# A change to a kernel

A Trainium2 kernel in raw Bass. Each change is traced through the code before it is run; then its result is given, and at the end why.

## The inputs

From the reference program:

~~~python
kernel_name = 'mk_audio_tower_d1_tok_audfeat256_r4_bad35e'
~~~

The reference program's inputs, by name, type and shape:

~~~text
x: float32 [64, 4, 256]
L0_tok_W1: float32 [64, 4]
L0_tok_b1: float32 [64]
L0_tok_W2: float32 [64, 64]
L0_tok_b2: float32 [64]
L0_tok_W3: float32 [64, 4]
L0_tok_b3: float32 [64]
L0_tok_W4: float32 [64, 64]
L0_tok_b4: float32 [64]
L0_attn_Wq: float32 [64, 64]
L0_attn_bq: float32 [64]
L0_attn_Wk: float32 [64, 64]
L0_attn_bk: float32 [64]
L0_attn_Wv: float32 [64, 64]
L0_attn_bv: float32 [64]
L0_attn_Wg: float32 [64, 192]
L0_attn_bg: float32 [192]
L0_attn_input_bias: float32 [64]
L0_attn_norm_scale: float32 [64]
L0_ffn_Wr: float32 [64, 8]
L0_ffn_br: float32 [8]
L0_ffn_W1: float32 [8, 64, 64]
L0_ffn_b1: float32 [8, 64]
L0_ffn_g1: float32 [8, 64]
L0_ffn_be1: float32 [8, 64]
L0_ffn_m1: float32 [8, 64]
L0_ffn_v1: float32 [8, 64]
L0_ffn_W2: float32 [8, 64, 64]
L0_ffn_b2: float32 [8, 64]
L0_ffn_g2: float32 [8, 64]
L0_ffn_be2: float32 [8, 64]
L0_ffn_m2: float32 [8, 64]
L0_ffn_v2: float32 [8, 64]
L0_ffn_Wo: float32 [8, 64, 64]
L0_ffn_bo: float32 [8, 64]
~~~

## The kernel

This version passes the check below. Parts that the changes do not touch are left out, as marked.

~~~python
from contextlib import ExitStack
import concourse.bass as bass
from concourse import mybir
F32 = mybir.dt.float32
ALU = mybir.AluOpType
ACT = mybir.ActivationFunctionType
AX_X = mybir.AxisListType.X
P = 128
D = 64
T = 256
NB = 64
GB = 8
SB = GB // 2
G = NB // GB
PC = SB * T
HC = PC // 2
C = 128
REF = 0.45
E = 8
LN_EXP, LN, EXP_TANH = "natural_log_exp_and_others", "natural_log", "exp_and_others"
EP = E // 2
UW = T + 1
FC = 512
NFC = NB // 2 * T // FC
TOK_EPS, RMS_EPS, BN_EPS = 1e-5, 1e-8, 1e-3
ROWS = ["tok_b1", "tok_b2", "tok_b3", "tok_b4", "bq", "bk", "bv", "bgi", "bgf", "bgo", "input_bias", "norm_scale"]
BN_ROWS = ["b1", "g1", "be1", "m1", "v1", "b2", "g2", "be2", "m2", "v2"]
NM, NV, NBN = 4, len(ROWS), len(BN_ROWS) * EP
SCORE_BANK = (0, 1, 2, 3, 0, 1, 0, 1)
JS = (2, 3, 0, 1)
JS_LAST = (2, 0, 3, 1)
WIDEST = -140.0
N_WARM = 14
RMS_SCALE = 2.0 ** 40
def build(nc, x, tok_W1, tok_b1, tok_W2, tok_b2, tok_W3, tok_b3, tok_W4, tok_b4, Wq, bq, Wk, bk, Wv, bv,
          Wg, bg, input_bias, norm_scale, Wr, br, W1, b1, g1, be1, m1, v1, W2, b2, g2, be2, m2, v2, Wo, bo, out):
    with ExitStack() as ctx:
        def sb(name, shape):
            return ctx.enter_context(nc.sbuf_tensor(name, shape, F32))
        def sem(name):
            return ctx.enter_context(nc.semaphore(name))
# ... lines 42 to 44 left out
        sum_mat = sb("sum_mat", [P, P])
        causal = sb("causal", [P, 3 * C])
# ... lines 47 to 61 left out
        HH = sb("HH", [P, NB // 2 * T])
# ... lines 63 to 65 left out
        X = sb("X", [4, GB * T])
        A = sb("A", [P, GB * T])
        CT = sb("CT", [P, PC])
        Z = sb("Z", [P, GB * T])
        U = sb("U", [P, GB * UW])
        UF = sb("UF", [P, GB * UW])
        SQ = sb("SQ", [P, PC])
        XC_IS = sb("XC_IS", [P, PC])
        RS_FS = sb("RS_FS", [P, PC])
        LF_UT = sb("LF_UT", [P, PC])
        LI = sb("LI", [P, PC])
        K_NN = sb("K_NN", [P, PC])
        KZ = sb("KZ", [P, 2, PC])
        Q = sb("Q", [P, PC])
        V = sb("V", [P, PC])
        EO = sb("EO", [P, PC])
        M = sb("M", [P, SB * UW])
        NC_ = sb("NC_", [P, PC])
        HR = sb("HR", [P, PC])
        AT = sb("AT", [P, GB, 3 * C])
        ends = sb("ends", [P, GB])
        lam = sb("lam", [P, GB])
        SQL = sb("SQL", [P, PC])
        RSL = sb("RSL", [P, PC])
        zeros = sb("zeros", [P, C])
        side = sb("side", [P, 2])
        wide_f = sb("wide_f", [P, 2])
        wide_i = ctx.enter_context(nc.sbuf_tensor("wide_i", [1, 1], mybir.dt.int32))
        sel = RSL[:, HC:HC + P]
# ... lines 95 to 99 left out
        w4_raw = RSL[0:D, P:2 * P]
        H1 = [A[:, 0:1024].rearrange("p (s c) -> p s c", s=2), A[:, 1024:2048].rearrange("p (s c) -> p s c", s=2)]
        H2 = [Z[:, 0:1024].rearrange("p (s c) -> p s c", s=2), Z[:, 1024:2048].rearrange("p (s c) -> p s c", s=2)]
        H2_AHEAD = [CT[:, :], Z[:, 1024:2048], U[:, 0:1024], KZ[:, 0, :], KZ[:, 1, :], RS_FS[:, :], Z[:, 0:1024]]
        H2_AHEAD = [v.rearrange("p (s c) -> p s c", s=2) for v in H2_AHEAD]
        WM = AT[:, 0:4, 0:T]
        BOW = LF_UT[:, 0:T]
        wb = K_NN[:, :].rearrange("p (t c) -> p t c", t=2)
        wn = M[:, 0:16].rearrange("p (t e) -> p t e", t=2)
        wx = M[:, 16:32].rearrange("p (t e) -> p t e", t=2)
        wmx, wsm, wrc = M[:, 32:34], M[:, 34:36], M[:, 36:38]
        wt = Q[0:E, 0:T]
        R1 = [SQ[:, 0:512], SQ[:, 512:1024]]
        RES = [XC_IS[:, 0:512], XC_IS[:, 512:1024]]
        OUTT = [V[:, 512 * f:512 * f + 512].rearrange("p (s n c) -> p s n c", s=2, n=2) for f in range(2)]
        TB = [ctx.enter_context(nc.psum_tensor(f"TB{j}", [P, 512], F32)) for j in range(4)]
        QB = [ctx.enter_context(nc.psum_tensor(f"QB{j}", [P, 512], F32)) for j in range(4)]
# ... lines 117 to 123 left out
        half = [slice(0, D), slice(D, P)]
        def hs(h):
            return slice(HC * h, HC * h + HC)
        def tc(j):
            return slice(512 * j, 512 * j + 512)
        def rowsof(ap, c=T):
            return ap.rearrange("p (n c) -> p n c", c=c)
        def hh(a, h):
            return HH[:, bass.ds(a * PC + HC * h, HC)]
        def xn2(a, h):
            return XN2[:, bass.ds(a * PC + HC * h, HC)]
        def col(name):
            i = ROWS.index(name)
            return cols[:, i:i + 1]
        def bn_cols(name):
            i = NV + BN_ROWS.index(name) * EP
            return cols[:, i:i + EP]
# ... lines 141 to 148 left out
        id_ready = sem("id_ready")
        mask_ready = sem("mask_ready")
        mats = sem("mats")
        side_ready = sem("side_ready")
        setup_mm = sem("setup_mm")
        setup_out = sem("setup_out")
        derived = sem("derived")
# ... lines 156 to 158 left out
        s = {n: sem(n) for n in (
            "ac_mm", "a_out", "c_out", "u0_out", "mix_relu", "mix_mm", "mix_add", "uf_out", "fin_mm", "fin_add", "h1_out",
            "lnc_mm", "sq_out", "xc_out", "var_mm", "rs_ln", "rs_out", "xn_out",
            "proj_mm", "f_out", "i_out", "k_out", "q_out", "v_out", "o_out", "kz_out",
            "f_abs", "f_exp", "f_log", "lf_out", "li_out", "m_out", "t1_out", "lf2_out", "lg_out",
            "o_abs", "o_exp", "o_log", "sp_out", "ee_out", "et_out",
            "fs_out", "is_out", "nc_out", "ends_out", "nd_out", "ar_out", "eu_out", "u_out", "lam_in", "lam_out",
# ... lines 166 to 173 left out
        def after(engine, semaphore, count):
            if not isinstance(count, int) or count > 0:
                engine.wait_ge(semaphore, count)
# ... lines 177 to 179 left out
        REC = 7
        ahead = {n: sem("ahead_" + n) for n in ("l1_mm", "h1", "l2_mm", "h2")}
        def settle(engine, it, mix, att, late):
            if mix:
                engine.wait_ge(s["feat_out"], SB * it)
            if att:
                engine.wait_ge(s["h1_out"], 2 * it)
            if late:
                engine.wait_ge(s["o_h"], 2 * it - 2)
# ... lines 189 to 202 left out
        N_AHEAD = 2 * EP - 1
        N_MIX, N_ATT, N_FFN, N_BN = NM + 5, 18, 11, len(BN_ROWS)
        def load_rows(engine, name, v):
            i, n = ROWS.index(name), 3 if v is bg else 1
            dst, loaded = (mix_rows[i:i + n, :], mix_loaded) if i < NM else (att_rows[i - NM:i - NM + n, :], att_loaded)
            engine.dma_start(dst.rearrange("a (t d) -> a t d", t=2),
                             v.rearrange("(a t d) -> a t d", a=n, t=1).to_broadcast([n, 2, D]))\
                .then_inc(loaded, 16)
        block = ctx.enter_context(nc.Block())
        @block.sync
        def _(sp):
            def load_x(g):
                return sp.dma_start(X[:, :].rearrange("d (b l) -> d b l", l=T),
                                    x[bass.ds(g * GB, GB)].rearrange("b d l -> d b l"))
            with nc.allow_non_contiguous_dma(reason="weights of 64 x 4"):
                sp.dma_start(wac[:, 0:D], tok_W1.rearrange("o d -> d o")).then_inc(mix_loaded, 16)
                sp.dma_start(wac[:, D:P], tok_W3.rearrange("o d -> d o")).then_inc(mix_loaded, 16)
            for n, v in (("tok_b1", tok_b1), ("tok_b2", tok_b2), ("tok_b3", tok_b3), ("tok_b4", tok_b4)):
                load_rows(sp, n, v)
            load_x(0).then_inc(x_in, 16)
            sp.wait_ge(mix_loaded, 16 * N_MIX)
            sp.wait_ge(w_cleared, 2)
            for i, w in enumerate((Wg[:, D:2 * D], Wg[:, 0:D], Wk, Wq, Wv, Wg[:, 2 * D:3 * D])):
                for h in range(2):
                    sp.dma_start(wproj[half[h], i, D * h:D * h + D], w).then_inc(att_loaded, 16)
            for n, v in (("bq", bq), ("bk", bk), ("bv", bv), ("bgi", bg), ("input_bias", input_bias),
                         ("norm_scale", norm_scale)):
                load_rows(sp, n, v)
            with sp.Fori(1, G) as g:
                sp.wait_ge(s["ac_mm"], 4 * g)
                load_x(g).then_inc(x_in, 16)
            sp.wait_ge(wide_ready, 1)
            wide = sp.value_load(wide_i[:, :], min_val=0, max_val=1)
            with sp.If(wide != 0):
                with sp.Fori(0, G) as g:
                    sp.wait_ge(s["ac_mm"], 4 * (g + G))
                    load_x(g).then_inc(x_in, 16)
            ov = out.rearrange("(g s f n) (p r) d -> g s f p n (r d)", g=G, s=2, f=2, n=2, r=2)
            with sp.Fori(0, G) as g:
                for f in range(2):
                    for k in range(2):
                        sp.wait_ge(b["tr_out"], 4 * g + 2 * f + k + 1)
                        sp.dma_start(ov[bass.ds(g, 1), k, f].rearrange("a p n c -> (a p) n c"),
                                     OUTT[f][:, k]).then_inc(stored[f], 16)
            for f in range(2):
                sp.wait_ge(stored[f], 16 * 2 * G)
        @block.gpsimd
        def _(pool):
# ... lines 251 to 260 left out
            nc.gpsimd.memset(M3[:, :, 0:1], 0.0).then_inc(cleared, 1)
            nc.gpsimd.memset(feat[:, :], 0.0).then_inc(cleared, 1)
            nc.gpsimd.memset(zeros[:, :], 0.0).then_inc(cleared, 1)
            nc.gpsimd.memset(ones_row[:, :], 1.0).then_inc(cleared, 1)
            nc.gpsimd.memset(causal[:, :], 1.0).then_inc(mask_ready, 1)
            pool.wait_ge(mask_ready, 1)
            for c in (0, 2):
# ... lines 268 to 276 left out
            for h in range(2):
                pool.dma_start(fw1[half[h], h, :, :].rearrange("d p (e h) -> d (p e) h", e=2),
                               W1.rearrange("e d h -> d e h")).then_inc(ffn_loaded, 16)
                pool.dma_start(fw2[half[h], :, D * h:D * h + D], w2v[h]).then_inc(ffn_loaded, 16)
                pool.dma_start(fwo[half[h], :, :], wov[h]).then_inc(ffn_loaded, 16)
                pool.dma_start(wr[half[h], :], Wr).then_inc(ffn_loaded, 16)
                pool.dma_start(bo_w[:, D * h:D * h + D], bo).then_inc(ffn_loaded, 16)
            pool.dma_start(br_row[:, :], br.rearrange("(a e) -> a e", a=1)).then_inc(ffn_loaded, 16)
            pool.wait_ge(cleared, 6)
            pool.wait_ge(side_ready, 4)
            def turn(it, att, late, plain=False):
                a, l = it - 1, it - 2
                gl = l - G if plain else l
                if plain:
                    settle(pool, it, False, att, late)
                if att:
                    pool.wait_ge(s["k_out"], 2 * a + 2)
                    if not plain:
                        pool.wait_ge(s["at_mm"], GB * a)
                    for k in range(2):
                        nc.gpsimd.tensor_tensor(KZ[:, k, :], K_NN[:, :], side[:, k:k + 1].to_broadcast([P, PC]),
                                                ALU.mult).then_inc(s["kz_out"], 1)
                if late:
                    for h in range(2):
                        pool.wait_ge(s["rr_out"], 2 * l + h + 1)
                        nc.gpsimd.tensor_tensor(RSL[:, hs(h)], HR[:, hs(h)], RSL[:, hs(h)], ALU.mult)\
                            .then_inc(s["y_out"], 1)
                if att:
                    pool.wait_ge(s["m_out"], SB * a + SB)
                    nc.gpsimd.tensor_tensor(rowsof(LF_UT[:, :]), rowsof(LF_UT[:, :]), M3[:, :, 0:T], ALU.add)\
                        .then_inc(s["t1_out"], 1)
                    pool.wait_ge(s["t1_out"], a + 1)
                    nc.gpsimd.tensor_tensor(rowsof(LF_UT[:, :]), rowsof(LF_UT[:, :]), M3[:, :, 1:UW], ALU.subtract)\
                        .then_inc(s["lf2_out"], 1)
                    nc.gpsimd.tensor_tensor(rowsof(LI[:, :]), rowsof(LI[:, :]), M3[:, :, 1:UW], ALU.subtract)\
                        .then_inc(s["lg_out"], 1)
                    pool.wait_ge(s["is_out"], a + 1)
                    pool.wait_ge(s["nd_out"], a + 1)
                    nc.gpsimd.tensor_tensor(LI[:, :], LI[:, :], NC_[:, :], ALU.add).then_inc(s["ar_out"], 1)
                    nc.gpsimd.tensor_tensor(XC_IS[:, :], XC_IS[:, :], K_NN[:, :], ALU.mult).then_inc(s["ik_out"], 1)
                    for h in range(2):
                        pool.wait_ge(s["eu_out"], a + 1)
                        pool.wait_ge(s["v_out"], 2 * a + h + 1)
                        nc.gpsimd.tensor_tensor(V[:, hs(h)], V[:, hs(h)], LI[:, hs(h)], ALU.mult)\
                            .then_inc(s["u_out"], 1)
                    for h in range(2):
                        pool.wait_ge(s["nn_out"], SB * a + 2 * h + 2)
                        nc.gpsimd.tensor_tensor(K_NN[:, hs(h)], K_NN[:, hs(h)], Q[:, hs(h)], ALU.mult)\
                            .then_inc(s["nq_out"], 1)
                    pool.wait_ge(s["sp_out"], a + 1)
                    nc.gpsimd.tensor_tensor(EO[:, :], EO[:, :], NC_[:, :], ALU.add).then_inc(s["ee_out"], 1)
                if late:
                    for n in range(SB):
                        pool.wait_ge(s["xn2_out"], 2 * l + n // 2 + 1)
                        pool.wait_ge(s["feat_out"], SB * l + n)
                        nc.gpsimd.tensor_tensor(feat[:, :], feat[:, :], XN2[:, bass.ds(gl * PC + T * n, T)], ALU.add)\
                            .then_inc(s["feat_out"], 1)
# ... lines 334 to 338 left out
            def plain_turn(it, mix, att, late, plain):
                if att or late:
                    turn(it, att, late, plain)
            def clear_feat():
                pool.wait_ge(s["feat_out"], SB * G)
                pool.wait_ge(ahead["h2"], 2 * N_AHEAD)
                nc.gpsimd.memset(feat[:, :], 0.0).then_inc(feat_cleared, 1)
                nc.gpsimd.memset(U3[:, :, 0:1], 0.0).then_inc(feat_cleared, 1)
                pool.wait_ge(feat_cleared, 2)
            plain_pass(pool, plain_turn, clear_feat)
            pool.wait_ge(b["bo_out"], 1)
            def residual(g):
                for f in range(2):
                    after(pool, b["res"], 2 * g - 1 + f)
                    nc.gpsimd.tensor_tensor(rowsof(R1[f]), rowsof(hh(g, f)),
                                            BOW.unsqueeze(1).to_broadcast([P, 2, T]), ALU.add).then_inc(b["res_a"], 1)
# ... lines 355 to 358 left out
        def _(act):
# ... lines 360 to 366 left out
            def inputs(it, js):
                for i in js:
                    j = JS[i]
                    act.wait_ge(s["ac_mm"], 4 * it + i + 1)
                    nc.scalar.activation(A3[half[0], 2 * j:2 * j + 2, :], rowsof(TB[j][half[0], :]), ACT.Identity,
                                         bias=a_bias[half[0], :]).then_inc(s["a_out"], 1)
                    nc.scalar.activation(A3[half[1], 2 * j:2 * j + 2, ::-1], rowsof(TB[j][half[0], :]), ACT.Identity,
                                         bias=a_bias[half[0], :]).then_inc(s["a_out"], 1)
            def relu(it, k, js):
                for i in js:
                    j = JS[i]
                    act.wait_ge(s["mix_add"], 28 * it + 4 * k + i + 1)
                    nc.scalar.activation(U3[:, 2 * j:2 * j + 2, 1:UW], Z3[:, 2 * j:2 * j + 2, :], ACT.Relu)\
                        .then_inc(s["mix_relu"], 1)
            def last_relu(it, js):
                for i in js:
                    j = JS_LAST[i]
                    act.wait_ge(s["mix_add"], 28 * it + 24 + i + 1)
                    nc.scalar.activation(UF3[half[0], 2 * j:2 * j + 2, 1:T], Z3[half[0], 2 * j:2 * j + 2, 0:T - 1],
                                         ACT.Relu).then_inc(s["uf_out"], 1)
                    nc.scalar.activation(UF3[half[1], 2 * j:2 * j + 2, 0:T - 1],
                                         Z3[half[1], 2 * j:2 * j + 2, T - 2::-1], ACT.Relu).then_inc(s["uf_out"], 1)
            def ahead_step(i, done=0):
                if i < N_AHEAD:
                    for k in range(2):
                        act.wait_ge(ahead["l1_mm"], 2 * (done + i) + k + 1)
                        nc.scalar.activation(H1[i % 2][:, k, :], TB[k][:, :], ACT.Relu,
                                             bias=bn_t[:, 0, i % EP:i % EP + 1],
                                             scale=bn_s[:, 0, i % EP:i % EP + 1]).then_inc(ahead["h1"], 1)
                if i > 0:
                    j = i - 1
                    for k in range(2):
                        act.wait_ge(ahead["l2_mm"], 2 * (done + j) + k + 1)
                        nc.scalar.activation(H2_AHEAD[j][:, k, :], TB[2 + k][:, :], ACT.Relu,
                                             bias=bn_t[:, 1, j % EP:j % EP + 1],
                                             scale=bn_s[:, 1, j % EP:j % EP + 1]).then_inc(ahead["h2"], 1)
            def turn(it, mix, att, late, plain=False):
# ... lines 404 to 509 left out
                if att:
                    act.wait_ge(s["lf_out"], a + 1)
                    act.wait_ge(s["o_out"], 2 * a + 2)
                    nc.scalar.activation(SQ[:, :], EO[:, :], ACT.Abs).then_inc(s["o_abs"], 1)
                    act.wait_ge(s["o_abs"], a + 1)
# ... lines 515 to 528 left out
                        nc.scalar.activation(RSL[:, hs(h)], RSL[:, hs(h)], ACT.Exp, scale=-0.5)\
                            .then_inc(s["rs2_out"], 1)
                if last:
                    ahead_step(4)
                if mix:
                    last_relu(it, (0, 1))
                if att and not plain:
# ... lines 536 to 540 left out
                if att:
                    for h in range(2):
                        act.wait_ge(s["den_mm"], 2 * a + h + 1)
                        nc.scalar.activation(K_NN[:, hs(h)], QB[2 + h][:, :], ACT.Square).then_inc(s["den_sq"], 1)
                if att and not plain:
                    act.wait_ge(s["lam_out"], a + 1)
                    for n in range(SB):
                        act.wait_ge(s["av_mm"], SB * a + n + 1)
                        nc.scalar.activation(SQ[:, C * n:C * n + C], QB[n][:, C:2 * C], ACT.Identity,
                                             scale=lam[:, 2 * n:2 * n + 1]).then_inc(s["tmp_out"], 1)
# ... lines 551 to 577 left out
            def h1(g, t):
                for k in range(2):
                    act.wait_ge(b["l1_mm"], 16 * g + 2 * t + k + 1)
                    count = 1 + 2 * N_AHEAD if isinstance(g, int) and k == 0 else 1
                    nc.scalar.activation(H1[t % 2][:, k, :], TB[k][:, :], ACT.Relu, bias=bn_t[:, 0, t % EP:t % EP + 1],
                                         scale=bn_s[:, 0, t % EP:t % EP + 1]).then_inc(b["h1"], count)
            def h2(g, t):
                for k in range(2):
                    act.wait_ge(b["l2_mm"], 16 * g + 2 * t + k + 1)
                    nc.scalar.activation(H2[t % 2][:, k, :], TB[2 + k][:, :], ACT.Relu,
                                         bias=bn_t[:, 1, t % EP:t % EP + 1],
                                         scale=bn_s[:, 1, t % EP:t % EP + 1]).then_inc(b["h2"], 1)
            def experts(g):
                for t in range(2 * EP):
                    h1(g, t)
                    h2(g, t - 1)
# ... lines 594 to 598 left out
        def _(pe):
# ... lines 600 to 608 left out
            def inputs(it, js):
                for j in js:
                    pe.matmul(TB[j][:, :], wac[:, :], X[:, tc(j)], start=True, stop=True).then_inc(s["ac_mm"], 1)
            def layer(it, k, js):
                for j in js:
                    if k == 0:
                        pe.wait_ge(s["u0_out"], 4 * it + JS.index(j) + 1)
                    else:
                        pe.wait_ge(s["mix_relu"], 24 * it + 4 * (k - 1) + JS.index(j) + 1)
                    pe.matmul(TB[j][:, :], w2T[:, :], U3[:, 2 * j:2 * j + 2, 0:T], start=True, stop=True)\
                        .then_inc(s["mix_mm"], 1)
            def project(a, l, p, late):
                freed = (None, "rs_ln", "f_out", "i_out", "k_out", "q_out")[p]
                for h in range(2):
                    if p == 0:
                        pe.wait_ge(s["xn_out"], 2 * a + h + 1)
                        if late:
                            pe.wait_ge(s["rms_add"], 2 * l + h + 1)
                    else:
                        pe.wait_ge(s[freed], 2 * a + h + 1)
                    pe.matmul(QB[2 - 2 * (p % 2) + h][:, :], wproj[:, p, :], XC_IS[:, hs(h)], start=True, stop=True)\
                        .then_inc(s["proj_mm"], 1)
            def scores(a, bs):
                for bb in bs:
                    k, n = bb // SB, bb % SB
                    bank = QB[SCORE_BANK[bb]]
                    if bb < 2:
                        pe.wait_ge(s["o_out"], 2 * a + bb + 1)
                    elif bb < 4:
                        pe.wait_ge(s["v_out"], 2 * a + bb - 1)
                    elif bb < 6:
                        pe.wait_ge(s["at_out"], GB * a + bb - 3)
                    else:
                        pe.wait_ge(s["at_out"], GB * a + bb - 1)
                    pe.matmul(bank[:, 0:T], KZ[:, k, T * n:T * n + C], Q[:, T * n:T * n + T], start=True, stop=True)
                    pe.matmul(bank[:, T:T + C], KZ[:, k, T * n + C:T * n + T], Q[:, T * n + C:T * n + T],
                              start=True, stop=True).then_inc(s["at_mm"], 1)
            def values(a, n):
                pe.wait_ge(s["at_out"], GB * a + GB)
                pe.wait_ge(s["ut_out"], 2 * a + min(n + 1, 2))
                if n >= 2:
                    pe.wait_ge(s["den_sq"], 2 * a + n - 1)
                for c, w in ((0, T), (1, C)):
                    for k in range(2):
                        mm = pe.matmul(QB[n][half[k], T * c:T * c + w],
                                       LF_UT[:, C * (2 * n + c) + D * k:C * (2 * n + c) + D * k + D],
                                       AT[:, SB * k + n, T * c:T * c + w], start=True, stop=True)
                mm.then_inc(s["av_mm"], 1)
            def final(it, h):
                pe.wait_ge(s["uf_out"], 8 * it + 4 * h + 4)
                for k in range(2):
                    n = SB * k + 2 * h
                    mm = pe.matmul(TB[h][half[k], :], w4T[:, :], UF3[:, n:n + 2, 0:T], start=True, stop=True)
                mm.then_inc(s["fin_mm"], 1)
            def ahead_step(i, done=0):
                for k in range(2):
                    if i < N_AHEAD:
                        if done + i > 0:
                            pe.wait_ge(ahead["h1"], 2 * (done + i))
                        pe.matmul(TB[k][:, :], fw1[:, k, i % EP, :], xn2(0, i // EP), start=True, stop=True)\
                            .then_inc(ahead["l1_mm"], 1)
                for k in range(2):
                    if i > 0:
                        j = i - 1
                        pe.wait_ge(ahead["h1"], 2 * (done + j) + k + 1)
                        if done + j > 0:
                            pe.wait_ge(ahead["h2"], 2 * (done + j))
                        pe.matmul(TB[2 + k][:, :], fw2[:, j % EP, :], H1[j % 2][:, k, :], start=True, stop=True)\
                            .then_inc(ahead["l2_mm"], 1)
            def turn(it, mix, att, late, plain=False):
# ... lines 679 to 730 left out
                if mix:
                    layer(it, 3, JS)
                if att and not plain:
                    pe.wait_ge(s["kz_out"], 2 * a + 2)
                    pe.wait_ge(s["q_out"], 2 * a + 2)
                    scores(a, range(0, 4))
                if last_late:
                    ahead_step(6)
                if mix:
                    layer(it, 4, JS)
                if late:
                    for h in range(2):
                        if att:
                            pe.wait_ge(s["at_out"], GB * a + 3 + h)
                        else:
                            pe.wait_ge(s["rms_add"], 2 * l + h + 1)
                        pe.wait_ge(s["h2_out"], 2 * l + h + 1)
                        pe.matmul(QB[2 + h][:, :], center_mat[:, :], hh(gl, h), start=True, stop=True)\
                            .then_inc(s["l2c_mm"], 1)
                if att and not plain:
                    scores(a, range(4, 6))
                if last:
                    ahead_step(3)
                if mix:
                    layer(it, 5, JS)
                if att and not plain:
                    scores(a, range(6, 8))
                if late:
                    for h in range(2):
                        pe.wait_ge(s["sq2_out"], 2 * l + h + 1)
# ... lines 761 to 767 left out
                if att and not plain:
                    for h in range(2):
                        pe.wait_ge(s["u_out"], 2 * a + h + 1)
                        pe.wait_ge(s["at_out"], GB * a + 6 + h + 1)
                        for c in range(4):
                            mm = pe.transpose(QB[h][:, C * c:C * c + C], V[:, HC * h + C * c:HC * h + C * c + C],
                                              ident[:, :])
                        mm.then_inc(s["ut_mm"], 1)
                if att:
                    for h in range(2):
                        pe.wait_ge(s["nq_out"], 2 * a + h + 1)
                        if late:
                            pe.wait_ge(s["rs2_ln"], 2 * l + h + 1)
                        if plain:
                            pe.wait_ge(s["v_out"], 2 * a + h + 1)
                        pe.matmul(QB[2 + h][:, :], sum_mat[:, :], K_NN[:, hs(h)], start=True, stop=True)\
                            .then_inc(s["den_mm"], 1)
                if att and plain:
                    for h in range(2):
                        with pe.Fori(0, D) as j:
                            J = (ga * 2 + h) * D + j
                            pe.wait_ge(s["kz_out"], 2 * a + 2)
                            pe.wait_ge(s["o_out"], 2 * a + 2)
                            pe.wait_ge(rec, J * REC + 2)
                            for k in range(2):
                                pe.matmul(QB[0][:, :], sel, KZ[:, k, hs(h)], start=(k == 0), stop=(k == 1))
                            pe.matmul(QB[1][:, :], sel, Q[:, hs(h)], start=True, stop=True).then_inc(bcast_mm, 1)
                for n in range(SB):
                    if att and not plain:
# ... lines 797 to 816 left out
            def wait_cleared():
                pe.wait_ge(feat_cleared, 2)
# ... lines 819 to 839 left out
            def l1(g, t):
                for k in range(2):
                    if not isinstance(g, int):
                        pe.wait_ge(b["h1"], 16 * g + 2 * t)
                    count = 1 + 2 * N_AHEAD if isinstance(g, int) and k == 0 else 1
                    pe.matmul(TB[k][:, :], fw1[:, k, t % EP, :], xn2(g, t // EP), start=True, stop=True)\
                        .then_inc(b["l1_mm"], count)
            def l2(g, t):
                for k in range(2):
                    pe.wait_ge(b["h1"], 16 * g + 2 * t + k + 1)
                    pe.wait_ge(b["h2"], 16 * g + 2 * t)
                    pe.matmul(TB[2 + k][:, :], fw2[:, t % EP, :], H1[t % 2][:, k, :], start=True, stop=True)\
                        .then_inc(b["l2_mm"], 1)
            def l3(g, t):
                f, p = t // EP % 2, t % EP
                if p == 0:
                    after(pe, b["res"], 2 * g - 1 + f)
                pe.wait_ge(b["hw"], 16 * g + 2 * t + 2)
                src = H2_AHEAD[t] if isinstance(g, int) and g == 0 and t < N_AHEAD else H2[t % 2]
                for k in range(2):
                    mm = pe.matmul(QB[f][half[k], :], fwo[:, p, :], src[:, k, :],
                                   start=(p == 0), stop=(p == EP - 1))
                if p == EP - 1:
                    mm.then_inc(b["l3_mm"], 1)
                return mm
            def turn_out(g, f):
                pe.wait_ge(b["res"], 2 * g + f + 1)
                after(pe, b["tr_out"], 4 * g - 2 + 2 * f)
                for n in range(2):
                    for r in range(2):
                        mm = pe.transpose(QB[2 + f][:, P * (2 * n + r):P * (2 * n + r) + P],
                                          RES[f][:, T * n + r:T * n + T:2], ident[:, :])
                mm.then_inc(b["tr_mm"], 1)
            def experts(g):
                for t in range(2 * EP):
                    l1(g, t)
                    l2(g, t - 1)
                    l3(g, t - 2)
                    if t == 3:
                        turn_out(g - 1, 1)
                    if t == EP + 3:
                        turn_out(g, 0)
# ... lines 882 to 892 left out
            turn_out(G - 1, 1)
        @block.vector
        def _(dve):
            for k in range(2):
                for h in range(2):
                    nc.vector.memset(side[half[h], k:k + 1], float(h == k)).then_inc(side_ready, 1)
            for m, v in ((mean_mat, 1.0 / D), (sum_mat, 1.0)):
                for h in range(2):
                    nc.vector.memset(m[half[h], D * h:D * h + D], v).then_inc(mats, 1)
                    nc.vector.memset(m[half[h], D * (1 - h):D * (1 - h) + D], 0.0).then_inc(mats, 1)
            dve.wait_ge(mats, 8)
            dve.wait_ge(id_ready, 2)
# ... lines 905 to 909 left out
            dve.wait_ge(setup_out, 3)
            nc.vector.tensor_tensor(a_bias, col("tok_b1"), col("tok_b2"), ALU.add).then_inc(derived, 1)
            nc.vector.scalar_tensor_tensor(out=c_bias, in0=col("tok_b4"), scalar=2.0, in1=col("tok_b3"),
                                           op0=ALU.mult, op1=ALU.add).then_inc(derived, 1)
            dve.wait_ge(cleared, 6)
            dve.wait_ge(mask_ready, 3)
            def add(it, k, js):
                for i, j in enumerate(js):
                    dve.wait_ge(s["mix_mm"], 28 * it + 4 * k + i + 1)
                    nc.vector.tensor_tensor(Z[:, tc(j)], TB[j][:, :], A[:, tc(j)], ALU.add).then_inc(s["mix_add"], 1)
            def start(it, js):
                for i in js:
                    j = JS[i]
                    dve.wait_ge(s["ac_mm"], 4 * it + i + 1)
                    nc.vector.tensor_copy(CT[half[j // 2], 512 * (j % 2):512 * (j % 2) + 512], TB[j][half[1], :])\
                        .then_inc(s["c_out"], 1)
                    dve.wait_ge(s["a_out"], 8 * it + 2 * i + 2)
                    nc.vector.tensor_scalar(U3[:, 2 * j:2 * j + 2, 1:UW], A3[:, 2 * j:2 * j + 2, :], 0.0, None,
                                            ALU.max).then_inc(s["u0_out"], 1)
            def scores(a, bs):
                for bb in bs:
                    dve.wait_ge(s["at_mm"], GB * a + bb + 1)
                    nc.vector.tensor_tensor(AT[:, bb, :], QB[SCORE_BANK[bb]][:, 0:3 * C], causal[:, :], ALU.mult)\
                        .then_inc(s["at_out"], 1)
            def turn(it, mix, att, late, plain=False):
                a, l = it - 1, it - 2
# ... lines 936 to 941 left out
                if att:
                    dve.wait_ge(s["nn_out"], SB * a)
                    for h in range(2):
                        dve.wait_ge(s["sq_out"], 2 * a + h + 1)
                        nc.vector.tensor_copy(XC_IS[:, hs(h)], QB[h][:, :]).then_inc(s["xc_out"], 1)
                if mix:
                    start(it, (2, 3))
# ... lines 949 to 955 left out
                if late:
                    dve.wait_ge(s["xn2_out"], 2 * l)
                    for h in range(2):
                        dve.wait_ge(s["den_out"], l + 1)
                        dve.wait_ge(s["rms_mm"], 2 * l + h + 1)
                        nc.vector.tensor_tensor(RSL[:, hs(h)], QB[2 + h][:, :], K_NN[:, hs(h)], ALU.add)\
                            .then_inc(s["rms_add"], 1)
                if mix:
                    add(it, 1, JS)
                if att:
                    if late:
                        dve.wait_ge(s["rms_add"], 2 * l + 2)
                    for h in range(2):
                        dve.wait_ge(s["proj_mm"], 12 * a + 4 + h + 1)
                        nc.vector.tensor_scalar(K_NN[:, hs(h)], QB[2 + h][:, :], col("bk"), 1.0 / 8.0, ALU.add,
                                                ALU.mult).then_inc(s["k_out"], 1)
                    for h in range(2):
                        dve.wait_ge(s["proj_mm"], 12 * a + 6 + h + 1)
                        nc.vector.tensor_scalar(Q[:, hs(h)], QB[h][:, :], col("bq"), None, ALU.add)\
                            .then_inc(s["q_out"], 1)
                    dve.wait_ge(s["i_out"], 2 * a + 2)
                    nc.vector.tensor_scalar(LI[:, :], LI[:, :], 10.0, None, ALU.mult).then_inc(s["li_out"], 1)
                    dve.wait_ge(s["f_log"], a + 1)
# ... lines 979 to 982 left out
                    for n in range(SB):
                        nc.vector.tensor_tensor_scan(M3[:, n, 1:UW], LF_UT[:, T * n:T * n + T], LI[:, T * n:T * n + T],
                                                     0.0, ALU.add, ALU.max).then_inc(s["m_out"], 1)
                if mix:
                    add(it, 2, JS)
# ... lines 988 to 995 left out
                if att and not plain:
# ... lines 997 to 1012 left out
                    nc.vector.tensor_scalar(lam[:, 1:GB:2], ends[:, 1:GB:2], REF, None, ALU.mult)\
                        .then_inc(s["lam_in"], 1)
                    nc.vector.tensor_copy(decay_ends[:, bass.ds(ga * GB, GB)], ends[:, :]).then_inc(s["ends_kept"], 1)
                if att and plain:
                    nc.vector.memset(NC_[:, :], 0.0).then_inc(s["nd_out"], 1)
# ... lines 1018 to 1028 left out
                if att:
                    dve.wait_ge(s["o_log"], a + 1)
                    nc.vector.scalar_tensor_tensor(out=EO[:, :], in0=EO[:, :], scalar=0.0, in1=SQ[:, :],
                                                   op0=ALU.max, op1=ALU.add).then_inc(s["sp_out"], 1)
                    dve.wait_ge(s["fs_out"], a + 1)
                    dve.wait_ge(s["ik_out"], a + 1)
                    dve.wait_ge(s["kz_out"], 2 * a + 2)
                    for n in range(SB):
                        r = slice(T * n, T * n + T)
                        nc.vector.tensor_tensor_scan(K_NN[:, r], RS_FS[:, r], XC_IS[:, r], 0.0, ALU.mult, ALU.add)\
                            .then_inc(s["nn_out"], 1)
                if att and not plain:
                    scores(a, range(6, 8))
# ... lines 1042 to 1048 left out
                            .then_inc(s["xn2_out"], 1)
                if att:
                    dve.wait_ge(s["den_sq"], 2 * a + 2)
                    nc.vector.tensor_scalar(K_NN[:, :], K_NN[:, :], 1e-12, RMS_EPS, ALU.max, ALU.mult)\
                        .then_inc(s["den_out"], 1)
                if att and plain:
                    for h in range(2):
                        with dve.Fori(0, D) as j:
                            J = (ga * 2 + h) * D + j
# ... lines 1058 to 1155 left out
            def weigh(g, t):
                run_ahead = isinstance(g, int) and g == 0 and t < N_AHEAD
                for k in range(2):
                    if run_ahead:
                        dve.wait_ge(ahead["h2"], 2 * t + k + 1)
                    else:
                        dve.wait_ge(b["h2"], 16 * g + 2 * t + k + 1)
                    v = rowsof((H2_AHEAD[t] if run_ahead else H2[t % 2])[:, k, :])
                    nc.vector.tensor_tensor(v, v, WM[:, t % EP, :].unsqueeze(1).to_broadcast([P, 2, T]), ALU.mult)\
                        .then_inc(b["hw"], 1)
            def finish(g, f):
                dve.wait_ge(b["l3_mm"], 2 * g + f + 1)
                dve.wait_ge(b["res_a"], 2 * g + f + 1)
                after(dve, b["tr_mm"], 2 * g - 1 + f)
                nc.vector.tensor_tensor(RES[f], QB[f][:, :], R1[f], ALU.add).then_inc(b["res"], 1)
            def token_major(g, f):
                dve.wait_ge(b["tr_mm"], 2 * g + f + 1)
                dve.wait_ge(stored[f], 32 * g)
                for k in range(2):
                    nc.vector.tensor_copy(OUTT[f][:, k].rearrange("p n (r d) -> p (n r) d", r=2),
                                          QB[2 + f][:, :].rearrange("p (m k d) -> p m k d", k=2, d=D)[:, :, k, :])\
                        .then_inc(b["tr_out"], 1)
            def experts(g, first=False):
                for t in range(2 * EP):
                    weigh(g, t)
                    if t == 1 and not first:
                        finish(g - 1, 1)
                    if t == 3 and not first:
                        token_major(g - 1, 1)
                    if t == EP + 1:
                        finish(g, 0)
                    if t == EP + 3:
                        token_major(g, 0)
# ... lines 1189 to 1193 left out
_INS = ["x", "tok_W1", "tok_b1", "tok_W2", "tok_b2", "tok_W3", "tok_b3", "tok_W4", "tok_b4",
# ... lines 1195 to 1197 left out
def kernel(**inputs):
# ... lines 1199 to 1203 left out
    for name in _INS:
        a = np.ascontiguousarray(inputs[name if name == "x" else "L0_" + name])
        arrays["in_" + name] = a
        args.append(nc.dram_tensor("in_" + name, a.shape, mybir.dt.from_np(a.dtype), kind="ExternalInput").ap())
    result = nc.dram_tensor("result", (NB, T, D), F32, kind="ExternalOutput").ap()
# ... lines 1209 to 1212 left out
~~~

## The check

Each version is built for the chip and then run in the instruction-level simulator with its race detector on. The run must end, and the outputs must be finite and agree with the reference within bounds. A version can fail by a data race, a semaphore race, a deadlock, NaN or inf, wrong values, a read of memory that it has not written, or a refusal by the build. The simulator fills memory that was never written with NaN and refuses most reads of bytes that still belong to an earlier tile. The race detector takes semaphore waits and drains, with what follows from them, as order. Queue order serves between TensorE's matmuls and transposes, except in the row-tile case below; on another engine it does not order a compute instruction's write after an earlier compute instruction's read, whatever the distance. It also counts as data races, when nothing orders them, two engines on one PSUM bank and 32-partition quadrant, reads included; two matmuls from different row tiles of one tiling mode into one bank and quadrant; and two Pool instructions in which different Q7 cores both read or both write the same 16 partitions, the cores being counted from each operand's start partition. A wait on an engine's compute instruction covers its earlier compute instructions. Most reads of SBUF or PSUM bytes last written under another tensor's name are refused, padding included.

## Change 1, to the kernel above

~~~diff
--- before.py
+++ after.py
@@ -74,8 +74,9 @@
         RS_FS = sb("RS_FS", [P, PC])
         LF_UT = sb("LF_UT", [P, PC])
         LI = sb("LI", [P, PC])
-        K_NN = sb("K_NN", [P, PC])
-        KZ = sb("KZ", [P, 2, PC])
+        NN = sb("NN", [P, PC])
+        K = sb("K", [P, PC])
+        H2_4 = sb("H2_4", [P, PC])
         Q = sb("Q", [P, PC])
         V = sb("V", [P, PC])
         EO = sb("EO", [P, PC])
@@ -88,7 +89,6 @@
         SQL = sb("SQL", [P, PC])
         RSL = sb("RSL", [P, PC])
         zeros = sb("zeros", [P, C])
-        side = sb("side", [P, 2])
         wide_f = sb("wide_f", [P, 2])
         wide_i = ctx.enter_context(nc.sbuf_tensor("wide_i", [1, 1], mybir.dt.int32))
         sel = RSL[:, HC:HC + P]
@@ -100,11 +100,11 @@
         w4_raw = RSL[0:D, P:2 * P]
         H1 = [A[:, 0:1024].rearrange("p (s c) -> p s c", s=2), A[:, 1024:2048].rearrange("p (s c) -> p s c", s=2)]
         H2 = [Z[:, 0:1024].rearrange("p (s c) -> p s c", s=2), Z[:, 1024:2048].rearrange("p (s c) -> p s c", s=2)]
-        H2_AHEAD = [CT[:, :], Z[:, 1024:2048], U[:, 0:1024], KZ[:, 0, :], KZ[:, 1, :], RS_FS[:, :], Z[:, 0:1024]]
+        H2_AHEAD = [CT[:, :], Z[:, 1024:2048], U[:, 0:1024], K[:, :], H2_4[:, :], RS_FS[:, :], Z[:, 0:1024]]
         H2_AHEAD = [v.rearrange("p (s c) -> p s c", s=2) for v in H2_AHEAD]
         WM = AT[:, 0:4, 0:T]
         BOW = LF_UT[:, 0:T]
-        wb = K_NN[:, :].rearrange("p (t c) -> p t c", t=2)
+        wb = NN[:, :].rearrange("p (t c) -> p t c", t=2)
         wn = M[:, 0:16].rearrange("p (t e) -> p t e", t=2)
         wx = M[:, 16:32].rearrange("p (t e) -> p t e", t=2)
         wmx, wsm, wrc = M[:, 32:34], M[:, 34:36], M[:, 36:38]
@@ -149,7 +149,6 @@
         id_ready = sem("id_ready")
         mask_ready = sem("mask_ready")
         mats = sem("mats")
-        side_ready = sem("side_ready")
         setup_mm = sem("setup_mm")
         setup_out = sem("setup_out")
         derived = sem("derived")
@@ -159,7 +158,7 @@
         s = {n: sem(n) for n in (
             "ac_mm", "a_out", "c_out", "u0_out", "mix_relu", "mix_mm", "mix_add", "uf_out", "fin_mm", "fin_add", "h1_out",
             "lnc_mm", "sq_out", "xc_out", "var_mm", "rs_ln", "rs_out", "xn_out",
-            "proj_mm", "f_out", "i_out", "k_out", "q_out", "v_out", "o_out", "kz_out",
+            "proj_mm", "f_out", "i_out", "k_out", "q_out", "v_out", "o_out",
             "f_abs", "f_exp", "f_log", "lf_out", "li_out", "m_out", "t1_out", "lf2_out", "lg_out",
             "o_abs", "o_exp", "o_log", "sp_out", "ee_out", "et_out",
             "fs_out", "is_out", "nc_out", "ends_out", "nd_out", "ar_out", "eu_out", "u_out", "lam_in", "lam_out",
@@ -283,19 +282,11 @@
                 pool.dma_start(bo_w[:, D * h:D * h + D], bo).then_inc(ffn_loaded, 16)
             pool.dma_start(br_row[:, :], br.rearrange("(a e) -> a e", a=1)).then_inc(ffn_loaded, 16)
             pool.wait_ge(cleared, 6)
-            pool.wait_ge(side_ready, 4)
             def turn(it, att, late, plain=False):
                 a, l = it - 1, it - 2
                 gl = l - G if plain else l
                 if plain:
                     settle(pool, it, False, att, late)
-                if att:
-                    pool.wait_ge(s["k_out"], 2 * a + 2)
-                    if not plain:
-                        pool.wait_ge(s["at_mm"], GB * a)
-                    for k in range(2):
-                        nc.gpsimd.tensor_tensor(KZ[:, k, :], K_NN[:, :], side[:, k:k + 1].to_broadcast([P, PC]),
-                                                ALU.mult).then_inc(s["kz_out"], 1)
                 if late:
                     for h in range(2):
                         pool.wait_ge(s["rr_out"], 2 * l + h + 1)
@@ -313,7 +304,8 @@
                     pool.wait_ge(s["is_out"], a + 1)
                     pool.wait_ge(s["nd_out"], a + 1)
                     nc.gpsimd.tensor_tensor(LI[:, :], LI[:, :], NC_[:, :], ALU.add).then_inc(s["ar_out"], 1)
-                    nc.gpsimd.tensor_tensor(XC_IS[:, :], XC_IS[:, :], K_NN[:, :], ALU.mult).then_inc(s["ik_out"], 1)
+                    pool.wait_ge(s["k_out"], 2 * a + 2)
+                    nc.gpsimd.tensor_tensor(XC_IS[:, :], XC_IS[:, :], K[:, :], ALU.mult).then_inc(s["ik_out"], 1)
                     for h in range(2):
                         pool.wait_ge(s["eu_out"], a + 1)
                         pool.wait_ge(s["v_out"], 2 * a + h + 1)
@@ -321,7 +313,7 @@
                             .then_inc(s["u_out"], 1)
                     for h in range(2):
                         pool.wait_ge(s["nn_out"], SB * a + 2 * h + 2)
-                        nc.gpsimd.tensor_tensor(K_NN[:, hs(h)], K_NN[:, hs(h)], Q[:, hs(h)], ALU.mult)\
+                        nc.gpsimd.tensor_tensor(NN[:, hs(h)], NN[:, hs(h)], Q[:, hs(h)], ALU.mult)\
                             .then_inc(s["nq_out"], 1)
                     pool.wait_ge(s["sp_out"], a + 1)
                     nc.gpsimd.tensor_tensor(EO[:, :], EO[:, :], NC_[:, :], ALU.add).then_inc(s["ee_out"], 1)
@@ -541,7 +533,7 @@
                 if att:
                     for h in range(2):
                         act.wait_ge(s["den_mm"], 2 * a + h + 1)
-                        nc.scalar.activation(K_NN[:, hs(h)], QB[2 + h][:, :], ACT.Square).then_inc(s["den_sq"], 1)
+                        nc.scalar.activation(NN[:, hs(h)], QB[2 + h][:, :], ACT.Square).then_inc(s["den_sq"], 1)
                 if att and not plain:
                     act.wait_ge(s["lam_out"], a + 1)
                     for n in range(SB):
@@ -630,19 +622,20 @@
                         .then_inc(s["proj_mm"], 1)
             def scores(a, bs):
                 for bb in bs:
-                    k, n = bb // SB, bb % SB
-                    bank = QB[SCORE_BANK[bb]]
                     if bb < 2:
                         pe.wait_ge(s["o_out"], 2 * a + bb + 1)
                     elif bb < 4:
                         pe.wait_ge(s["v_out"], 2 * a + bb - 1)
-                    elif bb < 6:
-                        pe.wait_ge(s["at_out"], GB * a + bb - 3)
                     else:
-                        pe.wait_ge(s["at_out"], GB * a + bb - 1)
-                    pe.matmul(bank[:, 0:T], KZ[:, k, T * n:T * n + C], Q[:, T * n:T * n + T], start=True, stop=True)
-                    pe.matmul(bank[:, T:T + C], KZ[:, k, T * n + C:T * n + T], Q[:, T * n + C:T * n + T],
-                              start=True, stop=True).then_inc(s["at_mm"], 1)
+                        pe.wait_ge(s["at_out"], GB * a + (bb - 3 if bb < 6 else bb - 1))
+                n = bs[0] // 2
+                for c, w in ((0, T), (1, C)):
+                    for k in range(2):
+                        bank, f = QB[SCORE_BANK[2 * n + k]], T * n + C * c
+                        mm = pe.matmul(bank[:, T * c:T * c + w], K[half[k], f:f + C], Q[half[k], f:f + w],
+                                       start=True, stop=True)
+                        if c == 1:
+                            mm.then_inc(s["at_mm"], 1)
             def values(a, n):
                 pe.wait_ge(s["at_out"], GB * a + GB)
                 pe.wait_ge(s["ut_out"], 2 * a + min(n + 1, 2))
@@ -731,9 +724,10 @@
                 if mix:
                     layer(it, 3, JS)
                 if att and not plain:
-                    pe.wait_ge(s["kz_out"], 2 * a + 2)
+                    pe.wait_ge(s["k_out"], 2 * a + 2)
                     pe.wait_ge(s["q_out"], 2 * a + 2)
-                    scores(a, range(0, 4))
+                    scores(a, (0, 1))
+                    scores(a, (2, 3))
                 if last_late:
                     ahead_step(6)
                 if mix:
@@ -748,13 +742,13 @@
                         pe.matmul(QB[2 + h][:, :], center_mat[:, :], hh(gl, h), start=True, stop=True)\
                             .then_inc(s["l2c_mm"], 1)
                 if att and not plain:
-                    scores(a, range(4, 6))
+                    scores(a, (4, 5))
                 if last:
                     ahead_step(3)
                 if mix:
                     layer(it, 5, JS)
                 if att and not plain:
-                    scores(a, range(6, 8))
+                    scores(a, (6, 7))
                 if late:
                     for h in range(2):
                         pe.wait_ge(s["sq2_out"], 2 * l + h + 1)
@@ -780,17 +774,16 @@
                             pe.wait_ge(s["rs2_ln"], 2 * l + h + 1)
                         if plain:
                             pe.wait_ge(s["v_out"], 2 * a + h + 1)
-                        pe.matmul(QB[2 + h][:, :], sum_mat[:, :], K_NN[:, hs(h)], start=True, stop=True)\
+                        pe.matmul(QB[2 + h][:, :], sum_mat[:, :], NN[:, hs(h)], start=True, stop=True)\
                             .then_inc(s["den_mm"], 1)
                 if att and plain:
                     for h in range(2):
                         with pe.Fori(0, D) as j:
                             J = (ga * 2 + h) * D + j
-                            pe.wait_ge(s["kz_out"], 2 * a + 2)
+                            pe.wait_ge(s["k_out"], 2 * a + 2)
                             pe.wait_ge(s["o_out"], 2 * a + 2)
                             pe.wait_ge(rec, J * REC + 2)
-                            for k in range(2):
-                                pe.matmul(QB[0][:, :], sel, KZ[:, k, hs(h)], start=(k == 0), stop=(k == 1))
+                            pe.matmul(QB[0][:, :], sel, K[:, hs(h)], start=True, stop=True)
                             pe.matmul(QB[1][:, :], sel, Q[:, hs(h)], start=True, stop=True).then_inc(bcast_mm, 1)
                 for n in range(SB):
                     if att and not plain:
@@ -893,9 +886,6 @@
             turn_out(G - 1, 1)
         @block.vector
         def _(dve):
-            for k in range(2):
-                for h in range(2):
-                    nc.vector.memset(side[half[h], k:k + 1], float(h == k)).then_inc(side_ready, 1)
             for m, v in ((mean_mat, 1.0 / D), (sum_mat, 1.0)):
                 for h in range(2):
                     nc.vector.memset(m[half[h], D * h:D * h + D], v).then_inc(mats, 1)
@@ -929,7 +919,7 @@
             def scores(a, bs):
                 for bb in bs:
                     dve.wait_ge(s["at_mm"], GB * a + bb + 1)
-                    nc.vector.tensor_tensor(AT[:, bb, :], QB[SCORE_BANK[bb]][:, 0:3 * C], causal[:, :], ALU.mult)\
+                    nc.vector.tensor_tensor(AT[:, SB * (bb % 2) + bb // 2, :], QB[SCORE_BANK[bb]][:, 0:3 * C], causal[:, :], ALU.mult)\
                         .then_inc(s["at_out"], 1)
             def turn(it, mix, att, late, plain=False):
                 a, l = it - 1, it - 2
@@ -958,16 +948,18 @@
                     for h in range(2):
                         dve.wait_ge(s["den_out"], l + 1)
                         dve.wait_ge(s["rms_mm"], 2 * l + h + 1)
-                        nc.vector.tensor_tensor(RSL[:, hs(h)], QB[2 + h][:, :], K_NN[:, hs(h)], ALU.add)\
+                        nc.vector.tensor_tensor(RSL[:, hs(h)], QB[2 + h][:, :], NN[:, hs(h)], ALU.add)\
                             .then_inc(s["rms_add"], 1)
                 if mix:
                     add(it, 1, JS)
                 if att:
                     if late:
-                        dve.wait_ge(s["rms_add"], 2 * l + 2)
+                        dve.wait_ge(s["ik_out"], a)
+                        if not plain:
+                            dve.wait_ge(s["at_mm"], GB * a)
                     for h in range(2):
                         dve.wait_ge(s["proj_mm"], 12 * a + 4 + h + 1)
-                        nc.vector.tensor_scalar(K_NN[:, hs(h)], QB[2 + h][:, :], col("bk"), 1.0 / 8.0, ALU.add,
+                        nc.vector.tensor_scalar(K[:, hs(h)], QB[2 + h][:, :], col("bk"), 1.0 / 8.0, ALU.add,
                                                 ALU.mult).then_inc(s["k_out"], 1)
                     for h in range(2):
                         dve.wait_ge(s["proj_mm"], 12 * a + 6 + h + 1)
@@ -1032,10 +1024,11 @@
                                                    op0=ALU.max, op1=ALU.add).then_inc(s["sp_out"], 1)
                     dve.wait_ge(s["fs_out"], a + 1)
                     dve.wait_ge(s["ik_out"], a + 1)
-                    dve.wait_ge(s["kz_out"], 2 * a + 2)
+                    if late:
+                        dve.wait_ge(s["rms_add"], 2 * l + 2)
                     for n in range(SB):
                         r = slice(T * n, T * n + T)
-                        nc.vector.tensor_tensor_scan(K_NN[:, r], RS_FS[:, r], XC_IS[:, r], 0.0, ALU.mult, ALU.add)\
+                        nc.vector.tensor_tensor_scan(NN[:, r], RS_FS[:, r], XC_IS[:, r], 0.0, ALU.mult, ALU.add)\
                             .then_inc(s["nn_out"], 1)
                 if att and not plain:
                     scores(a, range(6, 8))
@@ -1049,7 +1042,7 @@
                             .then_inc(s["xn2_out"], 1)
                 if att:
                     dve.wait_ge(s["den_sq"], 2 * a + 2)
-                    nc.vector.tensor_scalar(K_NN[:, :], K_NN[:, :], 1e-12, RMS_EPS, ALU.max, ALU.mult)\
+                    nc.vector.tensor_scalar(NN[:, :], NN[:, :], 1e-12, RMS_EPS, ALU.max, ALU.mult)\
                         .then_inc(s["den_out"], 1)
                 if att and plain:
                     for h in range(2):
~~~

### Trace

1. Hunks in order.
- Buffers: `K_NN` and `KZ` (4 + 8 KiB per partition) become `NN`, `K`, `H2_4` (4 KiB each). `side` goes.
- `H2_AHEAD[3]` becomes `K[:, :]`, `H2_AHEAD[4]` becomes `H2_4`. `wb` is on `NN`.
- Semaphores `side_ready` and `kz_out` go.
- Pool: the two `KZ` products and their waits (`k_out`, `at_mm`) go. The `ik_out` product reads `K` after a new `k_out` wait. The `nq_out` product uses `NN`.
- ACT: `den_sq` writes `NN`.
- PE `scores`: two 64-row matmuls per column block, from `K[half[k]]` and `Q[half[k]]`, into banks `SCORE_BANK[2n+k]`. Callers pass pairs and wait on `k_out`. `den_mm` reads `NN`. The plain broadcast is one matmul on `K`.
- DVE: the `side` memsets go; `AT` index is `SB*(bb%2)+bb//2`; `rms_add` reads `NN`; `k_out` writes `K` after `ik_out >= a` and `at_mm >= GB*a`; the scan writes `NN` after `rms_add`; `den_out` uses `NN`.

2. Space and names. 12 KiB before, 12 KiB after, less `side`. `K` is written by both halves of `k_out` before any printed reader, `NN` by the scan before `nq_out`, `H2_4` by ACT before `weigh`. No read of unwritten bytes appears.

3. Do the scores keep their values? Old `KZ[:, k]` was zero outside half k, so contracting 128 rows equals contracting the 64 rows of half k. `K[half[1], ...]` and `Q[half[1], ...]` both start at partition 64, a legal row position. Stationary columns are 128, moving columns 256 or 128. bb = 2n+k: bb=0 is (n0,k0) to AT slot 0; bb=1 is (n0,k1) to slot 4; bb=5 is (n2,k1) to slot 6; bb=7 to slot 7. `values` reads `AT[:, SB * k + n, ...]`, the same map.

4. Do different row tiles meet in one bank? Pair (0,1): k0 to bank 0, k1 to bank 1. Pair (2,3): banks 2 and 3. Pairs (4,5) and (6,7): banks 0 and 1. Row tile 0 always has an even bank and row tile 64 an odd one. No shared bank in any pair.

5. Bank reuse. bb=4 needs bank 0 read as bb=0: `at_out >= 8a+1`, and bb=5 `8a+2`. bb=6 needs `8a+5`, bb=7 `8a+6`. All waits of a pair stand first; for (6,7), `8a+6` needs only DVE on bb=5, whose matmul was issued in the previous pair. No cycle from that. `l2c_mm` takes bank 2+h after `8a+3+h`, and the transposes take bank h after `8a+7+h`, matching the read order.

6. Can `at_mm` be counted out of order? The c=1, k=0 matmul increments, then c=1, k=1. DVE's wait for 8a+2n+1 reads bank 2n. The Trainium skill's tensor engine page says matmuls start and end in program order, row tiles included, so the first increment is k=0's. Each c=0 matmul is earlier in the same row tile. A detector that unorders row tiles for increments would differ; that is a residual risk.

7. DVE's write of `K` in turn a. Earlier readers are scores of a-1 (`at_mm >= GB*a`) and Pool's product of a-1 (`ik_out >= a`). For a=0, `late` is false and there is no earlier reader. For a=1: `at_mm >= 8`, `ik_out >= 1`. For a=7: 56 and 7. Both counts are reached by the previous turn. In the plain pass, `clear_feat` waits for `ahead["h2"]` and PE has `wait_cleared`; the placement in `plain_pass` is left out.

8. `NN`. The scan overwrites what `rms_add` read: the added wait `2*l+2` covers it. `den_sq` of `NN` follows `den_mm`. The old `kz_out` wait protected Pool's read of `K_NN`, which no longer exists. The scan still waits on `ik_out`, for `XC_IS`. The plain broadcast of `K` equals the old sum over the two masked halves.

9. Who else writes `K`? ACT does, through `H2_AHEAD[3]`: in `ahead_step(4)` j=3, `nc.scalar.activation(H2_AHEAD[j][:, k, :], ...)`. It is printed under `if last:` in the turn, just before `last_relu` and before `den_sq`. Is that write ordered after every read of `K` in the same turn? PE readers: PE's `ahead_step(3)` stands between scores (4,5) and (6,7), so its `ahead_step(4)` comes later than (6,7). ACT waits on `ahead["l2_mm"] >= 7` and 8, which covers the score reads.

10. The other reader is new: Pool's `XC_IS * K`, incrementing `ik_out`. Before, Pool read `K_NN` there, while ACT overwrote `KZ[:, 0, :]`, which only PE read. What makes ACT or PE follow `ik_out = a+1`? Printed waiters are DVE before the scan, and whatever follows: `nn_out`, `nq_out`, `den_mm`, `at_out` of bb 6 and 7. PE's printed waits up to and including scores (6,7) reach only `at_out 8a+6`. That is bb=5, whereas bb=6 and 7 come after the scan.

11. ACT's other link is `eu_out`. Pool waits on it after `ik_out`, and it takes `LI` after `ar_out`. `ar_out` is the instruction before the product on `K`, so waiting on it covers nothing of the product. `u_out`, the next after, is waited on by PE at the `ut_mm` transposes. If PE's `ahead_step(4)` stands in the gap before them, that wait comes too late. It cannot stand after `values(a, 2)`, because that waits on `den_sq`, which ACT issues after `ahead_step(4)`; between the transposes and `den_mm` the lines are printed and hold no step. The likeliest place is the gap right after the `sq2_out` wait, before the transposes. The exact line is left out (turn).

12. Within `ahead_step(4)` itself: PE waits on `ahead["h1"]` and `ahead["h2"]` only, which are ACT increments. The l1 and l2 matmuls read `XN2` and `H1`, neither tied to this turn's Pool product. So nothing printed orders Pool's read of `K` before ACT's write; queue position on ACT says nothing about Pool. The late chain (`l2c_mm`, `sq2_out`, `rs2_ln`, `rs2_out`) starts from `at_out 8a+3+h` and earlier-group data, with no printed dependence on `ik_out`.

13. `H2_4` has no other user. `RS_FS` at step 6 is a turn later, unchanged.

14. Weighing. Score mapping, banks, and DVE's rewrites close. The open one is `K` in the last attention turn (a=7): Pool's `ik_out` product reads it while ACT's `ahead_step(4)` may write it, with no printed wait joining them. The old layout had no Pool reader on that buffer. Hidden waits in `turn` could close it. The forecast is a data race on `K`; the second risk is the row-tile order of `at_mm`.

Verdict before the run: it fails with a data race (chance of passing: 40 in 100).

### Result

The version failed with a data race.

~~~text
RaceCondition: Single-core race (core 0)
WRITE(K) without proper synchronization with prior op READ(K) which is Pool instruction #154, but this WRITE is only synchronized with Pool instructions through #153.
Prior Instruction I-312 :  PL TensorTensor wait:S[k_out]>=R[Pool_tmp_309] out=[dt.float32@XC_IS_set:[[1024, 128], [1, 1024]]] in=[dt.float32@XC_IS_set:[[1024, 128], [1, 1024]], dt.float32@K_set:[[1024, 128], [1, 1024]]] op=AluOpType.mult  update:S[ik_out]++1
Current Instruction I-1368 : ACT Activation wait:S[ahead_l2_mm]>=7 out=[dt.float32@K_set:[[1024, 128], [1, 512]]] in=[dt.float32@TB2_set:[[512, 128], [1, 512]], dt.float32@bn_t_set+7:[[8, 128], [1, 1]], dt.float32@bn_s_set+7:[[8, 128], [1, 1]], 0] func=ActivationFunctionType.Relu  update:S[ahead_h2]++1
~~~

## Trying a fix

Steps 9 to 12 and 14 found this. Pool #154 is the `ik_out` product reading `K`. #153 is `ar_out`. ACT's I-1368, waiting `ahead_l2_mm` >= 7, is `ahead_step(4)` writing `H2_AHEAD[3]` with k=0. ACT needs `ik_out` >= a+1 before that step.

~~~diff
--- before.py
+++ after.py
@@ -522,4 +522,5 @@
                             .then_inc(s["rs2_out"], 1)
                 if last:
+                    act.wait_ge(s["ik_out"], a + 1)
                     ahead_step(4)
                 if mix:
~~~

The wait orders both ACT writes of `K` after Pool's last read. The message shows `ar_out` already ordered before the write, and the product then needs only `k_out`, so a deadlock is unlikely. No buffer is added. Likely the last turn has a=7, making the count 8. Score pairs ran in earlier turns without complaint, which lowers the row-tile risk; the later reuse of `NN` as `wb` is still untried. Chance of passing: 86 in 100.

The patched version passed the check.

The pass confirms that one wait on the product's own increment closes the race. It cures the fault. What it gives up is an overlap: in `ahead_step(4)` the two `H1` activations, which do not touch `K`, now wait for Pool as well. The plain pass's use of `ik_out` and `K` is not shown to have been exercised, and the patched version was not run on a chip. No other printed place shows the same gap; the calls of `ahead_step` that pass `done` are left out, so a further write of `K` there cannot be judged here.

## Why change 1 failed

The rule that decides the case is in the message and is backed by the Trainium skill's architecture page: engines run independently and only semaphores order them. An overwrite therefore has to be ordered after each compute reader on another engine, by a wait that reaches the increment of that reader or of a later compute instruction or drain of its engine, directly or through a chain. In the passing kernel the product read `K_NN`, while ACT wrote `KZ[:, 0, :]`, which Pool did not read. A chip is exposed too: ACT could overwrite `K` before Pool reads it, corrupting `XC_IS` and the scan.

The trace in hindsight. Steps 9 to 12 decided it, and they hold on the pair of accesses and on the missing wait.

Recounted, one detail is false: step 6 says that DVE's wait for 8a+2n+1 reads bank 2n. That holds for n = 0 and 1 only; for n = 2 and n = 3 `SCORE_BANK[2n]` is 0, as step 4 has it. The fault does not depend on it. Step 11's "likeliest place" for PE's `ahead_step(4)` was a guess on left-out lines of `turn`, and it did not rule out the left-out part of the last loop before `values(a, 2)`. Step 7's plain-pass placement also rested on left-out lines.

The message settles the doubt about hidden waits in `turn`. The patched version keeps the row-split scores, so the residual `at_mm` doubt of step 6 does not trouble the checker.

To carry over. When merging buffers gives an aliased scratch buffer a new compute reader on another engine, check that each later overwriter waits, directly or through a chain, for that reader's increment or for that of a later compute instruction or drain of the reader's engine; a wait reaching only the instruction just before the reader is one short.
